# A change to a kernel

A Trainium2 kernel in raw Bass. Each change is traced through the code before it is run; then its result is given, and at the end why.

## The inputs

The reference program's inputs, by name, type and shape:

~~~text
L0_attn_x: float32 [1, 2048, 128]
L0_attn_Wq: float32 [128, 1024]
L0_attn_bq: float32 [1024]
L0_attn_Wk: float32 [128, 1024]
L0_attn_bk: float32 [1024]
L0_attn_Wv: float32 [128, 1024]
L0_attn_bv: float32 [1024]
L0_attn_Wo: float32 [1024, 128]
L0_attn_bo: float32 [128]
L0_ffn_gate_w: float32 [128, 8]
L0_ffn_w1: float32 [8, 128, 512]
L0_ffn_b1: float32 [8, 512]
L0_ffn_w2: float32 [8, 512, 128]
L0_ffn_b2: float32 [8, 128]
~~~

## The kernel

This version passes the check below. Parts that the changes do not touch are left out, as marked.

~~~python
import math
from contextlib import ExitStack
import numpy as np
import concourse.bass as bass
from concourse import mybir
ALU = mybir.AluOpType
ACT = mybir.ActivationFunctionType
AX = mybir.AxisListType
F32 = mybir.dt.float32
F32R = mybir.dt.float32r
U32 = mybir.dt.uint32
I32 = mybir.dt.int32
P = 128
T, D = 2048, 128
H, DH = 16, 64
HD = H * DH
# ... lines 17 to 19 left out
NC = T // P
SC = 4
NS = NC // SC
ST = SC * P
NP = H // 2
VW = DH + 1
CS = 2 * VW
GH = 4
NG = H // GH
FB = F // P
QK_JOBS = 2 * NP
V_JOBS = 2 * SC
K_JOBS = 2 * SC
GROUPS = SC * NG
# ... lines 34 to 40 stand in the diff
UNITS = tuple((i, range(SC)) for i in range(NS - 1)) + ((NS - 1, range(2)), (NS - 1, range(2, SC)))
NU = len(UNITS)
def full_after(tokens):
    return -(-(2 * tokens - E * (TB - 1)) // TB)
TABLES = (2, 3, 4)
FIRST = (0, full_after(T - SC * P), full_after(T - 2 * P))
NB = (2 * T + E * (TB - 1)) // TB
COUNT = (FIRST[1], FIRST[2] - FIRST[1], NB - FIRST[2])
PLACES = E * T
ROW = D + 2
# ... lines 51 to 61 left out
def moe_block(nc, x, Wq, bq, Wk, bk, Wv, bv, Wo, bo, gate_w, w1, b1, w2, b2,
              c_rot, c_pair, c_ident, c_small, c_tri, c_ids, c_blank, out, ybuf, zbuf, w1s):
    with ExitStack() as ctx:
        def sb(name, shape, dt=F32):
            return ctx.enter_context(nc.sbuf_tensor(name, shape, dt))
        def sem(name):
            return ctx.enter_context(nc.semaphore(name))
        ps = ctx.enter_context(nc.psum_tensor("ps", [P, 8, 512], F32))
        x_sb = sb("x_sb", [P, NC, D])
# ... lines 71 to 75 left out
        wo_sb = sb("wo_sb", [P, NP, D])
# ... lines 77 to 79 left out
        brows = sb("brows", [2 * NP + E * FB, P])
        bcols = sb("bcols", [P, 2 * NP + E * FB])
        bv_all = sb("bv_all", [P, HD])
        bo_all = sb("bo_all", [P, D])
        b2_sb = sb("b2_sb", [E, D])
        rot = sb("rot", [P, 4, NC])
        pair = sb("pair", [P, SC, P])
        ident = sb("ident", [P, P])
# ... lines 88 to 95 left out
        rstd = sb("rstd", [P, NC])
        veps = sb("veps", [P, NC])
        xh = sb("xh", [P, SC, D])
        xT_hi = sb("xT_hi", [P, ST], F32R)
        xT_lo = sb("xT_lo", [P, ST], F32R)
        cs4 = sb("cs4", [P, 4, SC])
        am = sb("am", [P, 2, 2, PH // 2, P])
        state = sb("state", [P, NP, CS])
        tcs = sb("tcs", [P, 2, H, VW])
        rden = sb("rden", [P, 2, H])
# ... lines 106 to 112 stand in the diff
        veps2 = sb("veps2", [P, SC])
        yr = sb("yr", [P, 2, SC, ROW])
        yT_hi = sb("yT_hi", [P, ST], F32R)
        yT_lo = sb("yT_lo", [P, ST], F32R)
        lg = sb("lg", [P, SC, E])
        top = sb("top", [P, SC, E])
        idx = sb("idx", [P, SC, E], U32)
        idxf = sb("idxf", [P, SC, 2])
        warm = sb("warm", [P, 1])
        holder = sb("holder", [P, 1])
# ... lines 123 to 139 left out
        combT = sb("combT", [E, SC, P])
        yb = [sb(f"yb{k}", [P, 2, ROW]) for k in range(2)]
        w1b = [sb("w1b0", [P, FW], F32R)]
        acc = x_sb
# ... lines 144 to 146 left out
        qT = sb_attn("qT", [P, NP, ST])
        kT = sb_attn("kT", [P, NP, ST])
        kn = sb_attn("kn", [P, SC, HD])
        w_in = [kn[:, k, :] for k in (3, 1, 2)]
# ... lines 151 to 158 left out
        z = sb("z", [P, ZR, 2, D])
        zt = sb("zt", [P, 2, 2, D])
        hT = sb("hT", [P, 2, FB, TB])
        zin = sb("zin", [P, 2, NC, D])
# ... lines 163 to 174 left out
        y_out = [sem(f"y_out{k}") for k in range(NU)]
# ... lines 176 to 193 left out
        big_ok = sem("big_ok")
# ... lines 195 to 198 left out
        kn_ok = sem("kn_ok")
# ... lines 200 to 210 left out
        oT_ps = sem("oT_ps")
        oT_ok = sem("oT_ok")
        wo_ps = sem("wo_ps")
        x2_open = sem("x2_open")
        x2_ok = sem("x2_ok")
# ... lines 216 to 235 left out
        cT_ps = sem("cT_ps")
        cT_ok = sem("cT_ok")
        b2_ps = sem("b2_ps")
        acc0_ok = sem("acc0_ok")
# ... lines 240 to 246 left out
        cnt_ok = sem("cnt_ok")
# ... lines 248 to 275 left out
        def _(sp):
            xv = x.rearrange("a (c p) d -> p (a c) d", p=P)
            sp.dma_start(x_sb[:, 0:SC, :], xv[:, 0:SC, :]).then_inc(x_in[0], 16)
            sp.dma_start(w_in[1], Wk).then_inc(wl_in[1], 16)
            sp.dma_start(ident[:], c_ident).then_inc(brow_in, 16)
# ... lines 281 to 287 left out
            sp.dma_start(bo_all[:], bo.rearrange("(a n) -> a n", a=1).broadcast_to([P, D])).then_inc(c_in, 16)
            for k in range(1, NS):
                sp.dma_start(x_sb[:, k * SC:(k + 1) * SC, :], xv[:, k * SC:(k + 1) * SC, :]).then_inc(x_in[k], 16)
            sp.dma_start(b2_sb[:], b2).then_inc(c_in, 16)
            sp.dma_start(small[:], c_small).then_inc(c_in, 16)
            sp.dma_start(wo_sb[:], Wo.rearrange("(b p) n -> p b n", p=P)).then_inc(c_in, 16)
# ... lines 294 to 319 left out
            sp.dma_start(w1s.rearrange("e p n -> p e n")[:, :, 2 * F:],
                         bcols[:, 2 * NP:].rearrange("p (e b) -> p e b", e=E)).then_inc(bias_out, 16)
# ... lines 322 to 328 left out
            for m in range(2 * SC):
                sp.wait_ge(big_ps, QK_JOBS + 2 * m + 1)
# ... lines 331 to 351 left out
            def load_rows(b):
                if b >= YR:
                    sp.wait_ge(z_out[(b - YR) % ZR], 32 * ((b - YR) // ZR + 1))
                at = sp.value_load(tab[0:1, 1, b:b + 1], min_val=0, max_val=PLACES)
                sp.dma_start(yb[b % YR][:], ybuf[bass.ds(at, TB), :].rearrange("(h p) w -> p h w", p=P)
                             ).then_inc(yb_in[b % YR], 16)
            def unit_landed(u):
                sp.wait_ge(y_out[u], 16 * 2 * len(UNITS[u][1]))
# ... lines 360 to 396 left out
            for k in range(NS):
                sp.wait_ge(out_ok, k + 1)
                sp.dma_start(ov[:, k * SC:(k + 1) * SC, :], acc[:, k * SC:(k + 1) * SC, :]).then_inc(stored, 16)
            sp.wait_ge(stored, 16 * NS)
        @block.gpsimd
        def _(pool):
# ... lines 403 to 425 left out
            def root(u):
                n = len(UNITS[u][1])
                pool.wait_ge(var2, u + 1)
                pool.tensor_tensor(rstd2[:, 0:n], veps2[:, 0:n], neg_half[:, 0:n], ALU.pow).then_inc(rstd2_ok, 1)
            def second_rows(u):
                i, cs = UNITS[u]
                here = slice(cs[0], cs[-1] + 1)
                if 1 <= u <= NS - 1:
                    pool.wait_ge(y_out[u - 1], 16 * 2 * SC)
                pool.tensor_copy(yr[:, :, here, D].bitcast(U32), ids[:, :, i * SC + cs[0]:i * SC + cs[-1] + 1])
                pool.wait_ge(yh_ok, u + 1)
                pool.tensor_copy(yr[:, 1, here, 0:D], yr[:, 0, here, 0:D]).then_inc(rows_ok, 1)
            def rows_out(u, m):
                cs = UNITS[u][1]
                if m == 0:
# ... lines 441 to 443 left out
                    pool.wait_ge(blank_out[UNITS[u][0]], 16 * (SC if u < NS - 1 else SC + 1))
                k, c = m // len(cs), cs[m % len(cs)]
                pool.indirect_dma_start(ybuf, bass.IndirectOffsetOnAxis(ap=slot[:, k, c:c + 1], axis=0),
                                        yr[:, k, c, :], None).then_inc(y_out[u], 16)
# ... lines 448 to 474 left out
            def results_out(b):
                pool.wait_ge(z_ok, b + 1)
                for h in range(2):
                    pool.indirect_dma_start(zbuf, bass.IndirectOffsetOnAxis(
                        ap=yb[b % YR][:, h, D:D + 1].bitcast(U32), axis=0),
# ... lines 480 to 494 left out
        def _(act):
            act.dma_start(brows[0:NP, :], bq.rearrange("(r p) -> r p", p=P)).then_inc(brow_in, 16)
            act.dma_start(brows[NP:2 * NP, :], bk.rearrange("(r p) -> r p", p=P)).then_inc(brow_in, 16)
            act.dma_start(brows[2 * NP:, :], b1.rearrange("e (b p) -> (e b) p", p=P)).then_inc(brow_in, 16)
            act.wait_ge(memsets, 1)
            act.activation(warm[:], neg_half[:, 0:1], ACT.Gelu)
            for k in (1, 2, 0):
                act.wait_ge(wl_in[k], 16)
                act.activation(w_hi[k][:], w_in[k], ACT.Copy).then_inc(whi_ok, 1)
                if k == 1:
                    act.wait_ge(bT_ps, 1)
                    act.activation(bcols[:], ps[:, 7, 0:2 * NP + E * FB], ACT.Copy).then_inc(bT_ok, 1)
                    act.wait_ge(xT_ps, 1)
                    act.activation(xT_hi[:], ps[:, 6, :], ACT.Copy).then_inc(xThi_ok, 1)
            act.wait_ge(row_in, 16 * 3)
            act.activation(gate_hi[:], gate_sb[:], ACT.Copy).then_inc(whi_ok, 1)
            act.wait_ge(bT_ok, 1)
            def weight_high(a):
                act.wait_ge(win_in[a % 2], 16 * (a // 2) + 16)
                if a < E:
                    if a >= 2:
                        act.wait_ge(stage_out[a % 2], 16 * (a // 2))
                    act.activation(stage[a % 2][:, 0:F], win[a % 2][:], ACT.Copy).then_inc(stage_hi, 1)
                else:
# ... lines 519 to 521 left out
                    else:
                        act.wait_ge(kn_ps, NS * K_JOBS)
                    act.activation(W[:, e, :].rearrange("p (b s d) -> p b s d", b=FB, s=2)[:, :, 0, :],
                                   win[a % 2][:].rearrange("p (b d) -> p b d", b=FB), ACT.Copy).then_inc(stage_hi, 1)
            def turn_out(i, c):
                for half in range(2):
                    act.wait_ge(oT_ps, i * 2 * SC + 2 * c + half + 1)
                    act.activation(oT[:, c % 2, half * 4:half * 4 + 4, :],
                                   ps[:, 6 + half, :].rearrange("p (a b) -> p a b", b=P), ACT.Copy
                                   ).then_inc(oT_ok, 1)
# ... lines 532 to 539 stand in the diff
                    dst = (kT if j < NP else qT)[:, j % NP, :]
                    col = (NP if j < NP else 0) + j % NP
                    act.wait_ge(big_ps, i * QK_JOBS + j + 1)
                    act.activation(dst, ps[:, j % 4, :], ACT.Relu, bias=bcols[:, col:col + 1]).then_inc(big_ok, 1)
                    if tail and j == OT_AT:
# ... lines 545 to 550 stand in the diff
            def y_turned(u, bank):
                n = len(UNITS[u][1]) * P
                act.wait_ge(yT_ps, u + 1)
                act.activation(yT_hi[:, 0:n], ps[:, bank, 0:n], ACT.Copy).then_inc(yThi_ok, 1)
            def share(u):
                cs = UNITS[u][1]
                act.wait_ge(gap_ok, u + 1)
                act.activation(th[:, cs[0]:cs[-1] + 1], gap[:, cs[0]:cs[-1] + 1], ACT.Tanh, scale=0.5).then_inc(th_ok, 1)
            def x_turned(i):
                act.wait_ge(xT_ps, i + 1)
                act.activation(xT_hi[:], ps[:, 6, :], ACT.Copy).then_inc(xThi_ok, 1)
            def comb_turned(i):
                act.wait_ge(cT_ps, i + 1)
                if i >= 1:
                    act.wait_ge(b2_ps, i)
                act.activation(combT[:], ps[0:E, 7, :].rearrange("p (a b) -> p a b", b=P), ACT.Copy).then_inc(cT_ok, 1)
            def out_sums(i, n):
                act.wait_ge(o_ps, i * GROUPS + n + 1)
                if n == 0:
                    act.wait_ge(v_rot, i * V_JOBS + V_JOBS)
                if n >= 2:
                    act.wait_ge(tcs_ok, i * GROUPS + n - 1)
                act.activation(os[:, n % 2, :, 0:CS], ps[:, 2 + 2 * (n % 2):4 + 2 * (n % 2), CS:2 * CS],
                               ACT.Copy).then_inc(os_ok, 1)
            def attention(i, tail):
                for n in range(GROUPS - 2):
                    c, g = n // NG, n % NG
                    if g == 2 and c >= 1:
                        turn_out(i, c - 1)
# ... lines 580 to 587 stand in the diff
                                       ).then_inc(tri_ok, 1)
                    if i == 0 and n in W_AT:
                        weight_high(W_AT.index(n))
                    if i == NS - 1 and n in W2_AT:
                        weight_high(E + 2 + W2_AT.index(n))
                    if n == GROUPS - 5 and i + 1 < NS:
                        x_turned(i + 1)
                turn_out(i, SC - 2)
            def last_pair(i):
                out_sums(i, GROUPS - 2)
# ... lines 598 to 604 left out
            def block_high(b):
                act.wait_ge(xb_ps, b - 1)
                act.activation(xb_hi(b), ps[:, 5, b % 2 * TB:b % 2 * TB + TB], ACT.Copy).then_inc(xbhi_ok, 1)
# ... lines 608 to 615 left out
            def high_odd(b):
# ... lines 617 to 619 left out
                act.activation(hT_hi[:, b % 2, 2:4, :], hT[:, b % 2, 2:4, :], ACT.Copy).then_inc(hhi1_ok, 1)
            def low_part(b):
# ... lines 622 to 624 left out
                for h in range(2):
                    last = act.activation(zt[:, b % 2, h, :], ps[:, 4, h * TB + D:h * TB + TB], ACT.Copy,
                                          scale=yb[b % YR][:, h, D + 1:D + 2])
# ... lines 628 to 643 left out
            high_odd(2)
            block_high(3)
            low_part(1)
            hidden(3)
            high_odd(3)
            block_high(4)
            low_part(2)
            hidden(4)
            high_odd(4)
            block_high(5)
# ... lines 654 to 660 stand in the diff
                if b + 2 < NB:
# ... lines 662 to 667 stand in the diff
            def norm1_stats(k):
                dve.wait_ge(x_in[k], 16)
                for c in range(k * SC, (k + 1) * SC):
                    last = dve.bn_stats(st6[:, c, :], x_sb[:, c, :])
                last.then_inc(bn1_ok, 1)
                dve.wait_ge(bn1_ok, k + 1)
                for c in range(k * SC, (k + 1) * SC):
                    last = dve.bn_aggr(mv[:, c, :], st6[:, c, :])
                last.then_inc(mv1_ok, 1)
                dve.wait_ge(mv1_ok, k + 1)
                dve.tensor_scalar(veps[:, k * SC:(k + 1) * SC], mv[:, k * SC:(k + 1) * SC, 1], EPS, None, ALU.add
                                  ).then_inc(var1, 1)
            def normed(i):
                for c in range(SC):
                    dve.tensor_scalar(xh[:, c, :], x_sb[:, i * SC + c, :],
                                      mv[:, i * SC + c, 0:1], rstd[:, i * SC + c:i * SC + c + 1],
                                      ALU.subtract, ALU.mult).then_inc(xh_ok, 1)
            def low_half(k, count):
                dve.wait_ge(whi_ok, count)
# ... lines 687 to 698 left out
            def values(i, m, tail):
                dve.wait_ge(v_ps, i * V_JOBS + m + 1)
                if tail and m == 0:
# ... lines 702 to 704 left out
                dve.tensor_tensor(vb[:, m % 2, :], ps[:, 4, :], bv_all[:, (m % 2) * 512:(m % 2) * 512 + 512],
                                  ALU.add).then_inc(v_add, 1)
# ... lines 707 to 712 left out
            def front(i, tail):
                angles(i)
                ones_columns(i)
                for m in range(V_JOBS):
                    if m == V_JOBS - 1:
                        if not tail:
                            dve.wait_ge(c_in, 16 * 4)
                        masked(i, 0)
                    if not tail and 4 <= m < NS + 3:
                        norm1_stats(m - 3)
                    values(i, m, tail)
                    if not tail and m == 0:
                        low_half(0, 3)
                        dve.wait_ge(whi_ok, 4)
                        dve.tensor_tensor(gate_lo[:], gate_sb[:], f32(gate_hi[:]), ALU.subtract).then_inc(wlo_ok, 1)
                    if tail and m == STATS_AFTER:
                        norm2_stats(i - 1)
                    if tail and m == NORM_AFTER:
# ... lines 731 to 736 stand in the diff
                        best_two(i - 1)
            def masked(i, p):
                c = p // 2
                if p % 2 == 0:
                    dve.wait_ge(pair_in[c], i * 16 + 16)
                dve.wait_ge(sc_ps, i * PAIRS + p + 1)
                if p >= 2:
                    dve.wait_ge(o_ps, i * GROUPS + 2 * p - 2)
                dve.tensor_tensor(am[:, p % 2, :, :, :],
                                  ps[:, 0:2, :].rearrange("p r (q t) -> p r q t", t=P),
                                  pair[:, c, None, None, :].broadcast_to([P, 2, PH // 2, P]), ALU.mult).then_inc(am_ok, 1)
            def taken(i, n, opening=False):
# ... lines 749 to 753 left out
                dve.tensor_tensor(state[:, 2 * g:2 * g + 2, :], ps[:, 2 + 2 * (n % 2):4 + 2 * (n % 2), 2 * CS:3 * CS],
                                  state[:, 2 * g:2 * g + 2, :], ALU.add).then_inc(st_ok, 1)
                taker = tcs[:, c % 2, g * GH:(g + 1) * GH, :].rearrange("p (r b) v -> p r (b v)", r=2)
                if opening:
                    dve.tensor_copy(taker, ob).then_inc(tcs_ok, 1)
                else:
                    dve.scalar_tensor_tensor(out=taker, in0=os[:, n % 2, :, 0:CS], scalar=cs4[:, 2, c:c + 1],
                                             in1=ob, op0=ALU.mult, op1=ALU.add).then_inc(tcs_ok, 1)
                if g == NG - 1:
                    dve.wait_ge(tcs_ok, i * GROUPS + n + 1)
                    dve.tensor_scalar(dmax[:, c % 2, :], tcs[:, c % 2, :, DH], cs4[:, 3, c:c + 1], None, ALU.max
# ... lines 765 to 773 stand in the diff
                    residual(i, SC - 1)
# ... lines 775 to 781 stand in the diff
                dve.wait_ge(bn2_ok, u + 1)
                dve.memset(holder[:], 0.0)
                for m in range(n):
                    last = dve.bn_aggr(mv2[:, m, :], st62[:, m, :])
                last.then_inc(mv2_ok, 1)
# ... lines 787 to 797 stand in the diff
                n = len(UNITS[u][1]) * P
                dve.wait_ge(yThi_ok, u + 1)
                dve.tensor_tensor(yT_lo[:, 0:n], ps[:, bank, 0:n], f32(yT_hi[:, 0:n]), ALU.subtract).then_inc(yTlo_ok, 1)
            def best_two(u, bank=7):
                cs = UNITS[u][1]
                n, here = len(cs), slice(cs[0], cs[-1] + 1)
                dve.wait_ge(lg_ps, u + 1)
                dve.tensor_copy(lg[:, here, :], ps[:, bank, 0:n * E].rearrange("p (c e) -> p c e", e=E)).then_inc(lg_ok, 1)
                dve.wait_ge(lg_ok, u + 1)
                dve.memset(holder[:], 0.0)
                for c in cs:
# ... lines 809 to 812 left out
                for c in cs:
# ... lines 814 to 823 left out
                                  ALU.is_equal).then_inc(hot_ok, 1)
                dve.wait_ge(hot_ok, u + 1)
                dve.tensor_tensor(any2[:, here, :], hot[:, 0, here, :], hot[:, 1, here, :], ALU.add).then_inc(any_ok, 1)
            def shares(u):
                cs = UNITS[u][1]
                here = slice(cs[0], cs[-1] + 1)
                wts = yr[:, :, here, D + 1]
                dve.wait_ge(th_ok, u + 1)
                dve.tensor_scalar(wts[:, 0, :], th[:, here], 0.5, 0.5, ALU.mult, ALU.add)
# ... lines 833 to 838 stand in the diff
                dve.tensor_tensor(comb[:], hotw[:, 0, :, :], hotw[:, 1, :, :], ALU.add).then_inc(comb_ok, 1)
            def places(u, bank=6):
                cs = UNITS[u][1]
                n, here = len(cs), slice(cs[0], cs[-1] + 1)
                dve.wait_ge(rank_ps, u + 1)
                dve.wait_ge(cnt_ok, u + 1)
                dve.tensor_tensor(pos[:, here, :], ps[:, bank, 0:n * E].rearrange("p (c e) -> p c e", e=E),
                                  cnt[:, None, :].broadcast_to([P, n, E]), ALU.add).then_inc(pos_ok, 1)
                dve.wait_ge(pos_ok, u + 1)
                dve.tensor_tensor(cnt[:], ps[:, bank, n * E:n * E + E], cnt[:], ALU.add).then_inc(cnt_ok, 1)
# ... lines 849 to 853 left out
                with nc.allow_low_precision(reason="whole numbers below 2**24"):
                    dve.tensor_reduce(slot[:, :, here], sel[:, :, here, :], AX.X, ALU.add).then_inc(slot_ok, 1)
            def full_blocks(t):
                dve.wait_ge(cnt_ok, TABLES[t] + 2)
                dve.tensor_tensor(nq8[:], cnt[0:QC, :], small[0:QC, 40:48], ALU.mult).then_inc(nq8_ok, 1)
                dve.wait_ge(nq8_ok, t + 1)
                dve.tensor_reduce(nq[:], nq8[:], AX.X, ALU.add).then_inc(nq_ok, 1)
# ... lines 861 to 866 left out
            def match_blocks(t, bank=7):
                n = COUNT[t]
                dve.wait_ge(pre_ps, t + 1)
                if t < len(TABLES) - 1:
                    dve.scalar_tensor_tensor(out=early[:], in0=ps[0:QC, bank, 256:258], scalar=float(n), in1=f32(ex[t][:]),
                                             op0=ALU.is_lt, op1=ALU.mult).then_inc(early_ok, 1)
                    dve.wait_ge(early_ok, t + 1)
                    dve.tensor_tensor(free[:], free[:], early[:], ALU.subtract).then_inc(left_ok, 1)
                dve.scalar_tensor_tensor(out=match[:, 0:n], in0=small[0:QC, 0:n], scalar=ps[0:QC, bank, 256:257],
                                         in1=f32(ex[t][:, 0:1]).broadcast_to([QC, n]),
                                         op0=ALU.is_equal, op1=ALU.mult).then_inc(match_ok, 1)
            def table(t, bank=7):
                n, at = COUNT[t], FIRST[t]
                dve.wait_ge(tab_ps, t + 1)
# ... lines 881 to 892 stand in the diff
                taken(i, GROUPS - 1)
                residual(i, SC - 2)
            def attention(i, tail):
                for p in range(1, PAIRS):
                    masked(i, p)
# ... lines 898 to 909 stand in the diff
                        table(0)
                    if i == NS - 1 and p == PAIRS - 1:
                        norm2_stats(i)
                        norm2(i)
                    for n in (2 * p - 2, 2 * p - 1):
                        taken(i, n, opening=not tail and n < NG)
                        if i == NS - 1 and n == GROUPS - 4:
                            normed2(i)
                    if tail and p == 1:
                        shares(i - 1)
                        combine(i - 1)
# ... lines 921 to 924 left out
                    if p == 4 and i + 1 < NS:
                        if not tail:
# ... lines 927 to 940 left out
            for i in range(1, NS):
                finish(i - 1)
                if i == 1:
                    dve.tensor_copy(cnt[:], small[:, 32:40]).then_inc(cnt_ok, 1)
# ... lines 945 to 963 left out
            def weighed(b):
# ... lines 965 to 967 left out
                for h in range(2):
                    last = dve.scalar_tensor_tensor(out=z[:, b % ZR, h, :], in0=ps[:, 4, h * TB:h * TB + D],
                                                    scalar=yb[b % YR][:, h, D + 1:D + 2], in1=zt[:, b % 2, h, :],
                                                    op0=ALU.mult, op1=ALU.add)
                last.then_inc(z_ok, 1)
            def add_results(k):
                dve.wait_ge(zin_in[k], 32)
                tile = acc[:, k * SC:(k + 1) * SC, :]
                dve.tensor_tensor(tile, tile, zin[:, 0, k * SC:(k + 1) * SC, :], ALU.add).then_inc(sum_ok, 1)
                dve.wait_ge(sum_ok, k + 1)
                dve.tensor_tensor(tile, tile, zin[:, 1, k * SC:(k + 1) * SC, :], ALU.add).then_inc(out_ok, 1)
# ... lines 979 to 982 left out
            residual(NS - 1, SC - 2)
# ... lines 984 to 1004 left out
            full_blocks(2)
            halves(2, 0)
            match_blocks(2, 6)
            halves(2, 1)
            weighed(1)
            table(2, 6)
            halves(3, 0)
            halves(3, 1)
            block_low(4)
# ... lines 1014 to 1025 stand in the diff
                if b + 2 < NB:
                    block_low(b + 2)
                if b + 1 < NB:
# ... lines 1029 to 1034 stand in the diff
        @block.tensor
        def _(pe):
            mm = pe.matmul
            def split3(o, a, b, part_a, part_b):
                mm(o, part_a(a[0]), part_b(b[0]), start=True, stop=False)
                mm(o, part_a(a[0]), part_b(b[1]), start=False, stop=False)
                return mm(o, part_a(a[1]), part_b(b[0]), start=False, stop=True)
            def turn_x(i):
                for c in range(SC):
                    pe.wait_ge(xh_ok, i * SC + c + 1)
                    last = pe.transpose(ps[:, 6, c * P:(c + 1) * P], xh[:, c, :], ident[:])
                last.then_inc(xT_ps, 1)
            def front(i, tail):
                pe.wait_ge(xThi_ok, i + 1)
                pe.wait_ge(xTlo_ok, i + 1)
                def block(j):
                    if j >= 4:
                        pe.wait_ge(big_ok, i * QK_JOBS + j - 3)
                    if not tail and j == NP:
                        pe.wait_ge(whi_ok, 3)
                        pe.wait_ge(wlo_ok, 3)
                    w, b = 1 if j < NP else 0, j % NP
                    split3(ps[:, j % 4, :], (w_hi[w], w_lo[w]), (xT_hi, xT_lo),
                           lambda t: t[:, b * P:(b + 1) * P], lambda t: t[:]).then_inc(big_ps, 1)
                def values(m):
                    if m >= 1:
                        pe.wait_ge(v_add, i * V_JOBS + m)
                    if not tail and m == 0:
                        pe.wait_ge(whi_ok, 2)
                        pe.wait_ge(wlo_ok, 2)
                    c, half = m // 2, m % 2
                    split3(ps[:, 4, :], (xT_hi, xT_lo), (w_hi[2], w_lo[2]),
# ... lines 1067 to 1079 stand in the diff
                        pe.wait_ge(tcs_ok, i * GROUPS)
                    if j in K_AT:
                        keys(K_AT[j])
                    block(j)
                    if j in V_AT:
                        values(V_AT[j])
                    if tail and j == OT_AT:
                        turn_out(i - 1, SC - 1)
                    if tail and j == WO_AT:
# ... lines 1089 to 1099 stand in the diff
                c = p // 2
                if p == 1:
                    pe.wait_ge(big_ok, i * QK_JOBS + QK_JOBS)
                if p >= 1:
                    pe.wait_ge(am_ok, i * PAIRS + p)
                for b in range(PH // 2):
                    for r in range(2):
                        rows, of = slice(64 * r, 64 * r + 64), p % 2 * (PH // 2) + b
                        last = mm(ps[:, r, b * P:(b + 1) * P], kT[rows, of, c * P:(c + 1) * P],
                                  qT[rows, of, c * P:(c + 1) * P], start=True, stop=True)
                last.then_inc(sc_ps, 1)
            def before(i, n):
                c, g = n // NG, n % NG
                if n == 1:
                    pe.wait_ge(v_add, i * V_JOBS + V_JOBS)
                    pe.wait_ge(kn_ok, i * K_JOBS + K_JOBS)
# ... lines 1116 to 1119 left out
                for q in range(2):
                    for r in range(2):
                        rows = slice(64 * r, 64 * r + 64)
                        mm(ps[:, 2 + 2 * (n % 2) + r, 0:2 * CS].rearrange("p (s b v) -> p b s v", s=2, b=2)[:, q, :, :],
# ... lines 1124 to 1126 left out
            def within(i, n, opening):
                c, g = n // NG, n % NG
                pe.wait_ge(am_ok, i * PAIRS + n // 2 + 1)
                if opening and n == 1:
                    pe.wait_ge(v_add, i * V_JOBS + V_JOBS)
                    pe.wait_ge(kn_ok, i * K_JOBS + K_JOBS)
                if opening and n >= 2:
                    pe.wait_ge(tcs_ok, i * GROUPS + n - 1)
                if g == 0:
                    pe.wait_ge(v_rot, i * V_JOBS + 2 * c + 2)
                    pe.wait_ge(kn_ok, i * K_JOBS + 2 * c + 2)
                    pe.wait_ge(vone, i + 1)
                for q in range(2):
                    for r in range(2):
                        for t in (64, 0):
                            mm(ps[t:t + 64, 2 + 2 * (n % 2) + r, q * VW:q * VW + VW],
# ... lines 1143 to 1145 left out
                for q in range(2):
                    for r in (1, 0):
                        last = mm(ps[64 * r:64 * r + 64, 2 + 2 * (n % 2) + q, 2 * CS:3 * CS],
                                  kn[:, c, (2 * g + q) * P + r * DH:(2 * g + q) * P + (r + 1) * DH],
                                  vcs[:, c, g * GH + 2 * r + q, :, :].rearrange("p s v -> p (s v)"),
                                  start=True, stop=True, skip_group_check=True)
                last.then_inc(o_ps, 1)
            def outputs(i, p, opening=False):
                for n in (2 * p, 2 * p + 1):
                    if not opening:
                        before(i, n)
                for n in (2 * p, 2 * p + 1):
                    within(i, n, opening)
# ... lines 1159 to 1165 stand in the diff
                        last = pe.transpose(ps[:, 6 + half, q * P:(q + 1) * P],
                                            on[:, c % 2, 2 * pr:2 * pr + 2, :].rearrange("p h d -> p (h d)"),
                                            ident[:])
# ... lines 1169 to 1176 stand in the diff
                for m, c in enumerate(UNITS[u][1]):
                    last = pe.transpose(ps[:, bank, m * P:(m + 1) * P], yr[:, 0, c, 0:D], ident[:])
                last.then_inc(yT_ps, 1)
            def gate(u, bank=7):
                pe.wait_ge(yThi_ok, u + 1)
                pe.wait_ge(yTlo_ok, u + 1)
                for c in range(len(UNITS[u][1])):
                    last = split3(ps[:, bank, c * E:(c + 1) * E], (yT_hi, yT_lo), (gate_hi, gate_lo),
                                  lambda t: t[:, c * P:(c + 1) * P], lambda t: t[:])
                last.then_inc(lg_ps, 1)
            def turn_comb(i):
                pe.wait_ge(comb_ok, i + 1)
                for c in range(SC):
                    last = pe.transpose(ps[0:E, 7, c * P:(c + 1) * P], comb[:, c, :], ident[:])
# ... lines 1191 to 1199 stand in the diff
                n = len(cs)
                pe.wait_ge(any_ok, u + 1)
                pe.wait_ge(tri_ok, 1)
                mm(ps[:, bank, 0:n * E], tri[:, 0, :], any2[:, cs[0]:cs[-1] + 1, :].rearrange("p c e -> p (c e)"),
                   start=True, stop=False, skip_group_check=True)
                for m in range(n):
                    last = mm(ps[:, bank, (m + 1) * E:(n + 1) * E].rearrange("p (c e) -> p c e", e=E), tri[:, 1, :],
                              any2[:, cs[m], None, :].broadcast_to([P, n - m, E]), start=False, stop=True,
                              skip_group_check=True)
                last.then_inc(rank_ps, 1)
            def blocks_before(t, bank=7):
                pe.wait_ge(ex_ok, t + 1)
                mm(ps[0:QC, bank, 256:258], tri[0:QC, 0, 0:QC], ex[t][:], start=True, stop=True,
                   skip_group_check=True).then_inc(pre_ps, 1)
            def block_table(t, bank=7):
                n = COUNT[t]
                pe.wait_ge(match_ok, t + 1)
                mm(ps[0:1, bank, 256:256 + n], small[0:QC, 50:51], match[:, 0:n], start=True, stop=True,
                   skip_group_check=True)
                mm(ps[0:1, bank, 288:288 + n], small[0:QC, 51:52], match[:, 0:n], start=True, stop=True,
                   skip_group_check=True).then_inc(tab_ps, 1)
            def first_rows():
                for b in range(2):
                    pe.wait_ge(yb_in[b], 16)
                    for h in range(2):
                        last = pe.transpose(ps[:, 6, b * TB + h * P:b * TB + h * P + P], yb[b][:, h, 0:D], ident[:])
                last.then_inc(xT_ps, 1)
            def attention(i, tail):
# ... lines 1228 to 1248 stand in the diff
                            pe.wait_ge(tab_ok, 1)
                        if p == PAIRS - 1 and i + 1 < NS:
                            pe.wait_ge(xThi_ok, i + 2)
                            pe.wait_ge(xTlo_ok, i + 2)
                        turn_out(i, p // 2 - 1)
                    if p % 2 == 0 and p >= 4:
                        if i == NS - 1 and p == 4:
                            pe.wait_ge(oT_ok, i * 2 * SC + 2)
                            blocks_before(0)
                        if i == NS - 1 and p == 6:
                            pe.wait_ge(oT_ok, i * 2 * SC + 4)
# ... lines 1260 to 1266 stand in the diff
            pe.wait_ge(brow_in, 16 * 4)
            pe.transpose(ps[:, 7, 0:2 * NP + E * FB], brows[:], ident[0:2 * NP + E * FB, 0:2 * NP + E * FB]
                         ).then_inc(bT_ps, 1)
            turn_x(0)
            pe.wait_ge(bT_ok, 1)
            pe.wait_ge(whi_ok, 1)
            pe.wait_ge(wlo_ok, 1)
            front(0, False)
            attention(0, False)
# ... lines 1276 to 1278 left out
            def block_rows(b):
# ... lines 1280 to 1285 left out
                for h in range(2):
                    last = pe.transpose(ps[:, 5, b % 2 * TB + h * P:b % 2 * TB + h * P + P], yb[b % YR][:, h, 0:D],
                                        ident[:])
# ... lines 1289 to 1310 left out
            def down(b):
# ... lines 1312 to 1316 left out
                for f in range(FB):
                    if f % 2 == 0:
                        pe.wait_ge(hlo_ok, 2 * b + f // 2 + 1)
                    for h in range(2):
                        w = W[:, bass.ds(which, 1), f * TB:f * TB + TB].rearrange("p e n -> p (e n)")
                        mm(ps[:, 4, h * TB:h * TB + TB], hT_hi[:, b % 2, f, h * P:h * P + P], w,
                           start=(f == 0 and h == 0), stop=(f == FB - 1), skip_group_check=True)
                        w = W[:, bass.ds(which, 1), f * TB:f * TB + D].rearrange("p e n -> p (e n)")
                        last = mm(ps[:, 4, h * TB + D:h * TB + TB], hT_lo[:, b % 2, f, h * P:h * P + P], w,
# ... lines 1326 to 1334 left out
            project(NS - 1, SC - 1)
            ranks(NS - 1)
# ... lines 1337 to 1339 left out
            pe.wait_ge(x2_ok, NS * SC)
            turn_y(NS, 7)
            pe.wait_ge(cnt_ok, NU)
# ... lines 1343 to 1348 left out
            ranks(NS, 7)
            hidden(3)
            pe.wait_ge(tab_ok, 2)
            blocks_before(2, 6)
            down(2)
            block_table(2, 6)
            block_rows(4)
            hidden(4)
            down(3)
# ... lines 1358 to 1373 stand in the diff
    angles = np.float32(math.pi / (2.0 * T)) * np.arange(T, dtype=np.float32)
    cosw, sinw = np.cos(angles).astype(np.float64), np.sin(angles).astype(np.float64)
    rot = np.stack([cosw, sinw, sinw / cosw, DEN_MIN / cosw]).astype(np.float32)
    rot = np.ascontiguousarray(rot.reshape(4, NC, P).transpose(2, 0, 1).reshape(P, 4 * NC))
    cos, sin = np.cos(angles).reshape(NC, P), np.sin(angles).reshape(NC, P)
    tan = (sin.astype(np.float64) / cos.astype(np.float64))
    pair = (1.0 + tan[:, :, None] * tan[:, None, :]) * np.triu(np.ones((P, P)))
    pair = np.ascontiguousarray(pair.transpose(1, 0, 2).astype(np.float32))
    q = np.arange(QC)
# ... lines 1383 to 1395 left out
    blank[:, D] = 0xFFFF
# ... lines 1397 to 1401 left out
def kernel(**inputs):
# ... lines 1403 to 1411 left out
    out = nc.dram_tensor("out", (1, T, D), F32, kind="ExternalOutput").ap()
    ybuf = nc.dram_tensor("ybuf", (PLACES + TB, ROW), F32).ap()
    zbuf = nc.dram_tensor("zbuf", (2 * T, D), F32).ap()
# ... lines 1415 to 1418 left out
~~~

## The check

Each version is built for the chip and then run in the instruction-level simulator with its race detector on. The run must end, and the outputs must be finite and agree with the reference within bounds. A version can fail by a data race, a semaphore race, a deadlock, NaN or inf, wrong values, a read of memory that it has not written, or a refusal by the build. The simulator fills memory that was never written with NaN and refuses most reads of bytes that still belong to an earlier tile.

## Change 1, to the kernel above

~~~diff
--- before.py
+++ after.py
@@ -34,7 +34,9 @@
 PH = 2 * GH
 PAIRS = GROUPS // 2
 V_AT = {2 * _m + 2: _m for _m in range(V_JOBS - 1)}
-K_AT = {NP + 1 + _m: _m for _m in range(K_JOBS - 1)}
+K_ORDER = ((0, 0), (1, 0), (2, 0), (0, 1), (1, 1), (2, 1), (3, 0), (3, 1))
+K_AT = {6: 0, 8: 1, 10: 2, 11: 3, 12: 4, 14: 5, 15: 6}
+COMB_AT, BIAS_AT, BIAS_AFTER = 7, 9, 4
 OT_AT, WO_AT, YT_AT, GATE_AT = 3, 5, 11, 14
 STATS_AFTER, NORM_AFTER, NORMED_AFTER, YLOW_AFTER, BEST_AFTER = 1, 2, 3, 5, 6
 TB = 2 * P
@@ -106,7 +108,6 @@
         dmax = sb("dmax", [P, 2, H])
         on = sb("on", [P, 2, H, DH])
         oT = sb("oT", [P, 2, NP, P])
-        x2 = sb("x2", [P, SC, D])
         mv2 = sb("mv2", [P, SC, 2])
         st62 = sb("st62", [P, SC, 6])
         rstd2 = sb("rstd2", [P, SC])
@@ -532,8 +533,8 @@
             def front(i, tail):
                 def keys(m):
                     act.wait_ge(kn_ps, i * K_JOBS + m + 1)
-                    act.activation(kn[:, m // 2, (m % 2) * 512:(m % 2) * 512 + 512], ps[:, 5, :], ACT.Copy
-                                   ).then_inc(kn_ok, 1)
+                    c, half = K_ORDER[m]
+                    act.activation(kn[:, c, half * 512:half * 512 + 512], ps[:, 5, :], ACT.Copy).then_inc(kn_ok, 1)
                 for j in range(QK_JOBS):
                     if j in K_AT:
                         keys(K_AT[j])
@@ -545,6 +546,8 @@
                         turn_out(i - 1, SC - 1)
                     if tail and j == YT_AT:
                         y_turned(i - 1, 6)
+                    if i >= 2 and j == COMB_AT:
+                        comb_turned(i - 2)
                     if i in (1, NS - 1) and j in W_FRONT:
                         weight_high((6 if i == 1 else E) + W_FRONT.index(j))
                 keys(K_JOBS - 1)
@@ -580,8 +583,6 @@
                     out_sums(i, n)
                     if tail and n == 1:
                         share(i - 1)
-                    if tail and n == 3:
-                        comb_turned(i - 1)
                     if i == 0 and n == 1:
                         act.wait_ge(blank_in, 16 * 3)
                         act.activation(tri[:].rearrange("p s (h d) -> p (s h) d", d=DH), on[:, 1, 0:4, :], ACT.Copy
@@ -654,7 +655,7 @@
             low_part(3)
             hidden(5)
             high_odd(5)
-            comb_turned(NS - 1)
+            comb_turned(NS - 2)
             block_high(6)
             low_part(4)
             for b in range(5, NB):
@@ -662,6 +663,8 @@
                     block_high(b + 2)
                 if b + 1 < NB:
                     hidden(b + 1)
+                if b == 6:
+                    comb_turned(NS - 1)
                 low_part(b)
         @block.vector
         def _(dve):
@@ -731,6 +734,8 @@
                         norm2(i - 1)
                     if tail and m == NORMED_AFTER:
                         normed2(i - 1)
+                    if i >= 2 and m == BIAS_AFTER:
+                        open_sum(i - 2)
                     if tail and m == YLOW_AFTER:
                         y_low(i - 1)
                     if tail and m == BEST_AFTER:
@@ -765,9 +770,11 @@
                                       ).then_inc(dmax_ok, 1)
                     dve.wait_ge(dmax_ok, i * SC + c + 1)
                     dve.reciprocal(rden[:, c % 2, :], dmax[:, c % 2, :]).then_inc(rden_ok, 1)
-            def residual(i, c):
-                dve.wait_ge(wo_ps, i * SC + c + 1)
-                dve.tensor_tensor(x2[:, c, :], ps[:, 7, 0:D], x2[:, c, :], ALU.add).then_inc(x2_ok, 1)
+            def residual(i, c, count=1):
+                dve.wait_ge(wo_ps, i * SC + c + count)
+                tile = acc[:, i * SC + c:i * SC + c + count, :]
+                dve.tensor_tensor(tile, ps[:, 7, 0:count * D].rearrange("p (c d) -> p c d", d=D), tile, ALU.add
+                                  ).then_inc(x2_ok, count)
             def norm2_stats(u):
                 i, cs = UNITS[u]
                 if cs[-1] == SC - 1:
@@ -775,7 +782,7 @@
                 dve.wait_ge(x2_ok, i * SC + cs[-1] + 1)
                 dve.memset(holder[:], 0.0)
                 for m, c in enumerate(cs):
-                    last = dve.bn_stats(st62[:, m, :], x2[:, c, :])
+                    last = dve.bn_stats(st62[:, m, :], acc[:, i * SC + c, :])
                 last.then_inc(bn2_ok, 1)
             def norm2(u):
                 n = len(UNITS[u][1])
@@ -787,11 +794,12 @@
                 dve.wait_ge(mv2_ok, u + 1)
                 dve.tensor_scalar(veps2[:, 0:n], mv2[:, 0:n, 1], EPS, None, ALU.add).then_inc(var2, 1)
             def normed2(u):
+                i, cs = UNITS[u]
                 dve.wait_ge(rstd2_ok, u + 1)
                 if 1 <= u <= NS - 1:
                     dve.wait_ge(y_out[u - 1], 16 * 2 * SC)
-                for m, c in enumerate(UNITS[u][1]):
-                    last = dve.tensor_scalar(yr[:, 0, c, 0:D], x2[:, c, :], mv2[:, m, 0:1], rstd2[:, m:m + 1],
+                for m, c in enumerate(cs):
+                    last = dve.tensor_scalar(yr[:, 0, c, 0:D], acc[:, i * SC + c, :], mv2[:, m, 0:1], rstd2[:, m:m + 1],
                                              ALU.subtract, ALU.mult)
                 last.then_inc(yh_ok, 1)
             def y_low(u, bank=6):
@@ -833,6 +841,8 @@
                 dve.tensor_scalar(wts[:, 1, :], th[:, here], -0.5, 0.5, ALU.mult, ALU.add).then_inc(wts_ok, 1)
             def combine(i):
                 dve.wait_ge(wts_ok, i + 1 if i < NS - 1 else NU)
+                if i >= 1:
+                    dve.wait_ge(cT_ps, i)
                 dve.tensor_tensor(hotw[:], hot[:], yr[:, :, :, D + 1][:, :, :, None].broadcast_to([P, 2, SC, E]), ALU.mult
                                   ).then_inc(hotw_ok, 1)
                 dve.wait_ge(hotw_ok, i + 1)
@@ -881,12 +891,14 @@
                 dve.tensor_copy(tab[:, 0, at:at + n], ps[0:1, bank, 256:256 + n])
                 dve.tensor_scalar(tab[:, 1, at:at + n], ps[0:1, bank, 288:288 + n], float(PLACES), None, ALU.add
                                   ).then_inc(tab_ok, 1)
-            def open_sum(i):
+            def open_sum(i, bank=7):
                 dve.wait_ge(b2_ps, i + 1)
-                dve.tensor_tensor(acc[:, i * SC:(i + 1) * SC, :], ps[:, 6, :].rearrange("p (c d) -> p c d", d=D),
-                                  x2[:], ALU.add).then_inc(acc0_ok, 1)
+                tile = acc[:, i * SC:(i + 1) * SC, :]
+                dve.tensor_tensor(tile, ps[:, bank, :].rearrange("p (c d) -> p c d", d=D), tile, ALU.add
+                                  ).then_inc(acc0_ok, 1)
             def open_residual(i):
-                dve.tensor_tensor(x2[:], x_sb[:, i * SC:(i + 1) * SC, :],
+                tile = x_sb[:, i * SC:(i + 1) * SC, :]
+                dve.tensor_tensor(tile, tile,
                                   bo_all[:, None, :].broadcast_to([P, SC, D]), ALU.add).then_inc(x2_open, 1)
             def finish(i):
                 taken(i, GROUPS - 2)
@@ -898,12 +910,12 @@
                     if p % 2 == 1 and p > 4:
                         if p == 5:
                             dve.wait_ge(x2_open, i + 1)
-                        residual(i, p // 2 - 2)
-                    if tail and p == 2:
+                        if i == NS - 1:
+                            residual(i, p // 2 - 2)
+                        elif p == 7:
+                            residual(i, 0, 2)
+                    if tail and p == 1:
                         places(i - 1)
-                    if tail and p == 3:
-                        open_sum(i - 1)
-                        dve.wait_ge(acc0_ok, i)
                     if i == NS - 1 and p == 5:
                         match_blocks(0)
                     if i == NS - 1 and p == PAIRS - 1:
@@ -1014,12 +1026,12 @@
             weighed(2)
             halves(4, 0)
             halves(4, 1)
-            combine(NS - 1)
             block_low(5)
             weighed(3)
             halves(5, 0)
             halves(5, 1)
-            open_sum(NS - 1)
+            open_sum(NS - 2)
+            combine(NS - 1)
             block_low(6)
             weighed(4)
             for b in range(5, NB):
@@ -1029,6 +1041,8 @@
                     halves(b + 1, 0)
                     halves(b + 1, 1)
                 weighed(b)
+                if b == 6:
+                    open_sum(NS - 1)
             dve.wait_ge(acc0_ok, NS)
             for k in range(NS):
                 add_results(k)
@@ -1067,13 +1081,15 @@
                            lambda t: t[:, c * P:(c + 1) * P], lambda t: t[:, half * 512:half * 512 + 512]
                            ).then_inc(v_ps, 1)
                 def keys(m):
+                    c, half = K_ORDER[m]
                     if m == 0:
+                        pe.wait_ge(big_ok, i * QK_JOBS + NP // 2)
+                    elif half == 1:
                         pe.wait_ge(big_ok, i * QK_JOBS + NP)
-                    else:
+                    if m >= 1:
                         pe.wait_ge(kn_ok, i * K_JOBS + m)
                     for q in range(4):
-                        last = pe.transpose(ps[:, 5, q * P:(q + 1) * P],
-                                            kT[:, (m % 2) * 4 + q, m // 2 * P:(m // 2 + 1) * P], ident[:])
+                        last = pe.transpose(ps[:, 5, q * P:(q + 1) * P], kT[:, half * 4 + q, c * P:(c + 1) * P], ident[:])
                     last.then_inc(kn_ps, 1)
                 for j in range(QK_JOBS):
                     if tail and j == 2:
@@ -1089,11 +1105,20 @@
                         project(i - 1, SC - 1)
                     if tail and j == YT_AT:
                         turn_y(i - 1)
+                    if i >= 2 and j == COMB_AT:
+                        pe.wait_ge(x2_ok, i * SC)
+                        turn_comb(i - 2)
+                    if i >= 2 and j == BIAS_AT:
+                        biases(i - 2)
                     if tail and j == GATE_AT:
+                        if i >= 2:
+                            pe.wait_ge(acc0_ok, i - 1)
                         gate(i - 1)
                 scores(i, 0)
                 values(V_JOBS - 1)
                 keys(K_JOBS - 1)
+                if tail:
+                    ranks(i - 1)
             def scores(i, p):
                 if p == 0:
                     pe.wait_ge(big_ok, i * QK_JOBS + QK_JOBS - 2)
@@ -1159,7 +1184,7 @@
             def turn_out(i, c):
                 pe.wait_ge(on_ok, i * SC + c + 1)
                 for half in range(2):
-                    if half == 1 and c >= 1:
+                    if half == 1 and c >= (1 if i == NS - 1 else 2):
                         pe.wait_ge(x2_ok, i * SC + c)
                     for q in range(4):
                         pr = half * 4 + q
@@ -1169,8 +1194,9 @@
                     last.then_inc(oT_ps, 1)
             def project(i, c):
                 pe.wait_ge(oT_ok, i * 2 * SC + 2 * c + 2)
+                at = D if c == 1 and i < NS - 1 else 0
                 for pr in range(NP):
-                    last = mm(ps[:, 7, 0:D], oT[:, c % 2, pr, :], wo_sb[:, pr, :], start=(pr == 0), stop=(pr == NP - 1))
+                    last = mm(ps[:, 7, at:at + D], oT[:, c % 2, pr, :], wo_sb[:, pr, :], start=(pr == 0), stop=(pr == NP - 1))
                 last.then_inc(wo_ps, 1)
             def turn_y(u, bank=6):
                 pe.wait_ge(yh_ok, u + 1)
@@ -1191,9 +1217,8 @@
                 last.then_inc(cT_ps, 1)
             def biases(i):
                 pe.wait_ge(cT_ok, i + 1)
-                pe.wait_ge(cnt_ok, i + 2 if i < NS - 1 else NU + 1)
                 for c in range(SC):
-                    last = mm(ps[:, 6, c * D:(c + 1) * D], combT[:, c, :], b2_sb[:], start=True, stop=True)
+                    last = mm(ps[:, 7, c * D:(c + 1) * D], combT[:, c, :], b2_sb[:], start=True, stop=True)
                 last.then_inc(b2_ps, 1)
             def ranks(u, bank=6):
                 cs = UNITS[u][1]
@@ -1228,21 +1253,15 @@
                 for p in range(1, PAIRS + 1):
                     if p < PAIRS:
                         scores(i, p)
-                    if tail and p == 2:
-                        ranks(i - 1)
-                    if tail and p == 3:
-                        biases(i - 1)
                     if i == NS - 1 and p == PAIRS:
                         pe.wait_ge(oT_ok, i * 2 * SC + 2 * (SC - 2) + 1)
                         first_rows()
                         pe.wait_ge(oT_ok, i * 2 * SC + 2 * (SC - 1))
                         turn_y(i, 7)
                     outputs(i, p - 1, opening=not tail and p <= 2)
-                    if tail and p == 2:
-                        turn_comb(i - 1)
                     if p % 2 == 1 and p >= 3:
                         if p == 3 and tail:
-                            pe.wait_ge(acc0_ok, i)
+                            pe.wait_ge(cnt_ok, i + 1)
                         if p == 5 and i == NS - 1:
                             pe.wait_ge(match_ok, 1)
                         if p == 7 and i == NS - 1:
@@ -1260,7 +1279,10 @@
                             block_table(0)
                         if i == NS - 1 and p == PAIRS:
                             pe.wait_ge(yTlo_ok, NS)
-                        project(i, p // 2 - 2)
+                        if i < NS - 1 and p == 6:
+                            project(i, 0)
+                        if i == NS - 1 or p >= 6:
+                            project(i, p // 2 - 2)
                     if p == PAIRS - 2 and i + 1 < NS:
                         pe.wait_ge(oT_ok, i * 2 * SC + 3)
                         turn_x(i + 1)
@@ -1358,16 +1380,21 @@
             block_rows(5)
             hidden(5)
             pe.wait_ge(tab_ok, 3)
-            turn_comb(NS - 1)
+            turn_comb(NS - 2)
             block_rows(6)
             down(4)
-            biases(NS - 1)
+            biases(NS - 2)
             for b in range(5, NB):
                 if b + 2 < NB:
                     block_rows(b + 2)
                 if b + 1 < NB:
                     hidden(b + 1)
+                if b == 6:
+                    pe.wait_ge(acc0_ok, NS - 1)
+                    turn_comb(NS - 1)
                 down(b)
+                if b == 6:
+                    biases(NS - 1)
 _INS = ["L0_attn_x", "L0_attn_Wq", "L0_attn_bq", "L0_attn_Wk", "L0_attn_bk", "L0_attn_Wv", "L0_attn_bv",
         "L0_attn_Wo", "L0_attn_bo", "L0_ffn_gate_w", "L0_ffn_w1", "L0_ffn_b1", "L0_ffn_w2", "L0_ffn_b2"]
 def shape_constants():
~~~

### Trace

1. Hunks in order, with NS=4, SC=4, NP=8, QK_JOBS=16, K_JOBS=8, V_JOBS=8, GROUPS=16, NG=4, PAIRS=8, NU=5.
 - Constants: `K_ORDER`, a new `K_AT`, and COMB_AT/BIAS_AT/BIAS_AFTER.
 - The `x2` buffer is removed; the residual now lives in `acc`, which is `x_sb`.
 - ACT: `keys` follow K_ORDER. `comb_turned(i-2)` moves to front j=7, and tail calls are renumbered.
 - DVE: `open_sum(i-2)` in front after m=4. `residual` takes a count. `norm2_stats`, `normed2`, `open_sum` and `open_residual` work on `acc`. `combine` waits on cT_ps. `places` moves to p=1, and tail calls move.
 - PE: `keys` waits; turn_comb at j=7, biases at j=9; gate waits acc0_ok; `ranks` at the front's end. `turn_out` drops its x2_ok wait for c=1 when i<3. `project` for c=1 goes to column D. `biases` moves from bank 6 to bank 7. The project calls at p=4 and p=6 become two at p=6. Tail calls move.

2. Keys. On PE at j=6, m=0 waits big_ok +4, and (0,0) reads kT blocks 0 to 3. ACT's keys(0) stands before its evacuation of j=6, with j=0..3 already issued, so there is no cycle. At j=11, m=3 is (0,1), which waits +8; ACT has passed j=7. keys(7) stays after the loop on both engines.
 Does the early write of kn[:,1] and kn[:,2] at i=0 hit staged weights? `w_in = [kn[:, k, :] for k in (3, 1, 2)]`. Slot 1 is written after keys(1) at j=8, and PE waited `wlo_ok, 1` before front. Slot 2 follows j=10, after `wlo_ok, 2` in values(0). Slot 3 first comes at j=15, after `wlo_ok, 3` at j=8. The order in which DVE makes the halves is partly left out, but these are the counts the weights themselves use.

3. The in-place residual. `open_residual(i)` adds bo to tile i of x_sb; normed(i) read that tile on the same engine earlier, and every norm1_stats is issued by the end of front(0). Its call site is left out. Residual then updates single tiles, and norm2_stats waits `x2_ok, i*SC+cs[-1]+1`. open_sum(i-2) in front(i) comes one whole attention after normed2(i-2). Tile i-2 is finished by then.

4. Counts for the combine chain. Front(2): turn_comb(0) waits comb_ok 1, given by combine(0) in attention(1), and x2_ok 8, given by residual(1,3) within norm2_stats(1) after values(1). ACT comb_turned(0) waits cT_ps 1. biases(0) at j=9 waits cT_ok 1. DVE open_sum(0) after values(4), which PE issues at j=10, waits b2_ps 1. gate(1) at j=14 waits acc0_ok 1. Front(3) repeats with 2.
 combine(1) waits cT_ps 1 and combine(2) waits 2, both already posted by the fronts.

5. The tail: does turn_comb(2), on bank 7, overrun places(4,7)? PE waits `tab_ok, 3`; table(2) follows full_blocks(2), which waits cnt_ok TABLES[2]+2=6, the last places. biases(2) waits cT_ok 3 before rewriting bank 7. DVE then runs open_sum(2) (b2_ps 3) and combine(3) (cT_ps 3). At b=6 PE waits acc0_ok 3 and runs turn_comb(3), down(6), biases(3); ACT runs comb_turned(3) before low_part(6), and DVE open_sum(3) after weighed(6). The four acc0_ok increments meet `acc0_ok, NS`. No cycle.

6. Ranks at the front's end use bank 6. gate(i-1) has waited yTlo_ok, so y_low's read of bank 6 is over. turn_out(i,0) at p=3 rewrites bank 6 after `cnt_ok, i + 1`: one initial increment plus i places. This holds.

7. The paired projection, for i=0,1,2. PE per trip is scores(p), outputs(p-1), then turn_out or project.
 - p=3: turn_out(i,0), banks 6 and 7.
 - p=4: nothing now, since `if i == NS - 1 or p >= 6` is false.
 - p=5: turn_out(i,1), banks 6 and 7; half 1 skips x2_ok because c=1 < 2.
 - p=6: project(i,0) into bank 7 columns 0:128, project(i,1) into 128:256.
 - p=7: turn_out(i,2), half 1 waiting x2_ok 4i+2.
 - p=8: project(i,2).
 DVE at p=7 runs residual(i,0,2), which waits wo_ps 4i+2 and adds 2 to x2_ok, so p=7 on PE is released. The Trainium skill gives compute semaphores an increment of 1; whether an amount of 2 is refused is not shown by any printed line.

8. Is turn_out(i,0)'s data safe from turn_out(i,1) at p=5, with project(i,0)'s oT_ok wait gone from p=4? turn_out(i,1) waits `on_ok, i*SC+2`, which rests on group 7's result. ACT's out_sums(7) comes after its turn_out(i,0) at n=6 (g=2, c=1). The chain covers it, so far as the left-out on_ok line allows.

9. The same question at p=6: what holds project(i,0) until ACT has read bank 7 for turn_out(i,1)? The write is `mm(ps[:, 7, at:at + D], ...)` with at=0. Its only wait is `pe.wait_ge(oT_ok, i * 2 * SC + 2 * c + 2)` with c=0, that is 8i+2. ACT's copy of turn_out(i,1) half 1 out of `ps[:, 6 + half, :]` posts 8i+4. So the wait is met by the copies for c=0 alone, two short.
 project(i,1) does wait 8i+4, but it is issued afterwards.

10. Does another PE wait between p=5's turn_out and p=6's project cover it? scores(6) waits am_ok 8i+6, from masked(5), which rests on o_ps. outputs(5) is before(10), before(11), within(10), within(11). The within calls wait am_ok 8i+6 only (g=2 and 3, not opening).
 Lines 1116 to 1119 of before are left out. On ACT, turn_out(i,1) is issued in trip n=10, ahead of out_sums(10). The bank reuse in before(11) needs group 9, whose out_sums comes before that turn_out. A wait for out_sums(10) there would need o_ps of group 10, which PE posts only in within(10), after before(11); that would stall PE for ever, so before cannot hold that wait.
 The p=6 branch has extra waits only under `i == NS - 1`. Nothing printed orders ACT's read before PE's write.

11. In the old order, project(i,0) stood at p=4, before turn_out(i,1), and half 1 of c=1 waited for x2_ok 4i+1. The i=3 path keeps that. In i=0..2, PE can write bank 7 on all partitions while ScalarE reads it, and columns 0:128 of turned heads can be lost. The PSUM page calls a TensorE write against a ScalarE read in one bank and quadrant a collision, with no hardware arbitration.

12. Weighing. The missing order occurs first in attention(0), p=6, on every schedule, whether or not the copy happens to be early. Wrong values are possible if ACT is late, but the unordered pair itself is met first. No deadlock was found, and the increment of 2 is a lesser doubt. The forecast is a data race on PSUM bank 7 between project(i,0) and ACT's second copy of turn_out(i,1).

Verdict before the run: it fails with a data race (chance of passing: 12 in 100).

### Result

The version failed with a data race.

~~~text
PsumBankConflict: PSUM bank conflict (core 0): PE WRITE(ps) and the earlier Activation READ(ps) both use PSUM bank 7, partitions 0-31, and nothing orders them: the earlier instruction is Activation instruction #53 and engine PE is only synchronized with Activation instructions through #51.
Prior Instruction I-1407 : ACT Activation wait:S[oT_ps]>=4 out=[dt.float32@oT_set+1536:[[2048, 128], [1, 512]]] in=[dt.float32@ps_set+3584:[[4096, 128], [1, 512]], 0, 1, 0] func=ActivationFunctionType.Copy  update:S[oT_ok]++1
Current Instruction I-3983 :  PE Matmult wait:S[oT_ok]>=2 out=[dt.float32@ps_set+3584:[[4096, 128], [1, 128]]] in=[dt.float32@wo_sb_set:[[1024, 128], [1, 128]], dt.float32@oT_set:[[2048, 128], [1, 128]]] start_tensor_calc=True stop_tensor_calc=False tile_size=(128, 128) tile_position=(0, 0) 
~~~

## Trying a fix

Step 9 found this fault. `I-3983` is `project(0, 0)`, waiting `S[oT_ok]>=2`; `I-1407`, Activation #53 with `S[oT_ps]>=4`, is the second copy of `turn_out(0, 1)` from bank 7. PE knows Activation only through #51. The repair must make `project(i, 0)` wait for count 4.

~~~diff
--- before.py
+++ after.py
@@ -1281,4 +1281,5 @@
                             pe.wait_ge(yTlo_ok, NS)
                         if i < NS - 1 and p == 6:
+                            pe.wait_ge(oT_ok, i * 2 * SC + 4)
                             project(i, 0)
                         if i == NS - 1 or p >= 6:
~~~

The fourth `oT_ok` increment of the trip comes with the very copy named, so both projections write bank 7 after it. `project(i, 1)` already needed that count and PE posted both halves at p=5, so no new cycle arises. `project(i, 2)` and the NS-1 path keep their own waits. What remains is a fault that the first one hid, in the in-place residual, the moved combine chain or a left-out line; the other bank 7 handovers printed appear ordered. Chance of passing: 82 in 100.

The patched version passed the check.

The run confirms that one wait for `i * 2 * SC + 4` before `project(i, 0)` clears the race and uncovers no second fault; the patched version was not run on a chip. It cures the fault. Only a start of `project(i, 0)` before the copy has read bank 7, the unsafe overlap itself, is given up. The same wait inside `project`, for c = 0 and i < NS - 1, would serve equally.

## Why change 1 failed

A matmul may write a bank and quadrant of PSUM that another engine reads only when it is ordered after that read, for example by a wait that counts the read or through a chain of other waits. The rule comes from the message and from the Trainium skill's PSUM page, by which the hardware does not arbitrate a TensorE write against a ScalarE read in one bank and quadrant, raises an error, and mostly returns wrong data to the reader. Before the change, `project(i, 0)` preceded `turn_out(i, 1)`, whose half 1 waited for `x2_ok`.

The trace in hindsight. The forecast was right. Step 9 decided it, and its count, two short, holds. Step 10 found no other printed wait; its part on `before` rested on left-out lines 1116 to 1119, closed by a deadlock argument only for a wait on out_sums(10), and the message's "only synchronized with Activation instructions through #51" settles it. Steps 2, 3 and 8 also leaned on left-out lines. Step 3 says that the residual updates single tiles; for i = 0 to 2 the call `residual(i, 0, 2)` updates two at once, as step 7 has it, which does not touch the forecast. The doubt of step 7 about an increment of 2 is settled for the build and the simulator, since the patched version keeps `then_inc(x2_ok, count)`.

To carry over. When a matmul is moved past a later transpose into the same PSUM bank, check that a wait, its own or one in a chain before it, orders it after the evacuation of that later transpose, and not only after the copies that feed its own operand.
